# A change to a kernel

A Trainium2 kernel in Tile for eight cores. Each change is traced through the code before it is run; then its result is given, and at the end why.

## The inputs

From the reference program:

~~~python
kernel_name = 'mk_xattn_ffn_d1_seqx_r4_17b2b6'
~~~

The reference program's inputs, by name, type and shape, before any split over the cores:

~~~text
x: bfloat16 [1, 2048, 256]
ctx_1024: bfloat16 [1, 1601, 256]
L0_xattn_w1: bfloat16 [256, 1024]
L0_xattn_b1: bfloat16 [1024]
L0_xattn_w2: bfloat16 [1024, 256]
L0_xattn_b2: bfloat16 [256]
L0_xattn_g1: bfloat16 [256]
L0_xattn_beta1: bfloat16 [256]
L0_xattn_g2: bfloat16 [256]
L0_xattn_beta2: bfloat16 [256]
L0_xattn_g3: bfloat16 [256]
L0_xattn_beta3: bfloat16 [256]
L0_ffn_wg: bfloat16 [8, 256]
L0_ffn_w1: bfloat16 [8, 512, 256]
L0_ffn_w3: bfloat16 [8, 512, 256]
L0_ffn_w2: bfloat16 [8, 256, 512]
~~~

## The kernel

This version passes the check below.

~~~python
import numpy as np
import ml_dtypes
import concourse.bass as bass
import concourse.tile as tile
from concourse import mybir
BF = mybir.dt.bfloat16
F32 = mybir.dt.float32
ACTF = mybir.ActivationFunctionType
ALU = mybir.AluOpType
AX = mybir.AxisListType
EPS = 1e-5
NEG = -30000.0
def input_shard_spec():
    return {}
def kernel(tc: tile.TileContext, ins: dict, outs: list) -> None:
    nc = tc.nc
    out = outs[0]
    x = ins["x"][0, :, :]
    ctx = ins["ctx_1024"][0, :, :]
    P = 128
    D = 256
    NK = 16
    NC = 13
    NTANH = 4
    pp = np.arange(128)[None, :, None]
    qq = 8 * np.arange(16)[None, None, :] + np.arange(8)[:, None, None]
    diag_np = np.where(pp <= qq, 0.0, NEG).astype(ml_dtypes.bfloat16)
    diag_d = nc.inline_tensor(diag_np, name="diagmask")
    identf_d = nc.inline_tensor(np.eye(128).astype(np.float32), name="identity32")
    ident_d = nc.inline_tensor(np.eye(128).astype(ml_dtypes.bfloat16), name="identity")
    pid_s = nc.sync.partition_id()
    pid_g = nc.gpsimd.partition_id()
    from contextlib import ExitStack
    es = ExitStack()
    with es:
        const = es.enter_context(tc.tile_pool(name="const", bufs=1))
        work = es.enter_context(tc.tile_pool(name="work", bufs=3))
        small = es.enter_context(tc.tile_pool(name="small", bufs=6))
        psS = es.enter_context(tc.tile_pool(name="psS", bufs=6, space=bass.MemoryType.PSUM))
        psO = es.enter_context(tc.tile_pool(name="psO", bufs=1, space=bass.MemoryType.PSUM))
        psT = es.enter_context(tc.tile_pool(name="psT", bufs=1, space=bass.MemoryType.PSUM))
        nc.scalar.preload_act_table_set("natural_log_exp_and_others")
        ident = const.tile([P, P], BF, name="ident")
        nc.gpsimd.dma_start(out=ident[:], in_=ident_d[:, :])
        dmask = const.tile([P, 16], BF, name="dmask")
        nc.gpsimd.dma_start(out=dmask[:], in_=diag_d[bass.ds(pid_g, 1), :, :].rearrange("c p i -> p (c i)"))
        xq = const.tile([P, 2, D], BF, name="xq")
        nc.sync.dma_start(
            out=xq[:],
            in_=x.rearrange("(t p c) d -> p t c d", c=8, p=P)[:, :, bass.ds(pid_s, 1), :].rearrange("p t c d -> p t (c d)"),
        )
        xk = const.tile([P, NK, D], BF, name="xk")
        for g in range(4):
            nc.sync.dma_start(out=xk[:, 4 * g:4 * g + 4, :], in_=x[512 * g:512 * g + 512, :].rearrange("(j p) d -> p j d", p=P))
        vecs = const.tile([16, P], BF, name="vecs")
        for r, nme, n in ((0, "L0_xattn_g1", 2), (2, "L0_xattn_beta1", 2), (4, "L0_xattn_g2", 2), (6, "L0_xattn_beta2", 2), (8, "L0_xattn_b1", 8)):
            nc.sync.dma_start(out=vecs[r:r + n, :], in_=ins[nme][:].rearrange("(r p) -> r p", p=P))
        wgn = const.tile([8, D], BF, name="wgn")
        nc.sync.dma_start(out=wgn[:], in_=ins["L0_ffn_wg"][:, :])
        identf = const.tile([P, P], F32, name="identf")
        nc.sync.dma_start(out=identf[:], in_=identf_d[:, :])
        rows = {}
        for nme in ("L0_xattn_g1", "L0_xattn_beta1", "L0_xattn_g2", "L0_xattn_beta2", "L0_xattn_b2", "L0_xattn_g3", "L0_xattn_beta3"):
            tt = const.tile([P, D], BF, name="row_" + nme[9:])
            nc.sync.dma_start(out=tt[:], in_=ins[nme][:][None, :].to_broadcast([P, D]))
            rows[nme[9:]] = tt
        ones = const.tile([P, 512], BF, name="ones")
        nc.vector.memset(ones[:], 1.0)
        epst = const.tile([P, 1], F32, name="epst")
        nc.vector.memset(epst[:], EPS)
        mhalf = const.tile([P, 1], F32, name="mhalf")
        nc.vector.memset(mhalf[:], -0.5)
        warm = psO.tile([P, 512], F32, name="o")
        for i in range(14):
            nc.tensor.matmul(warm[:], lhsT=ones[:, 0:P], rhs=ones[:], start=True, stop=True)
        mask = const.tile([P, 9 * P], BF, name="mask")
        nc.gpsimd.memset(mask[:, 0:1024], 0.0)
        for jj in range(1, 8):
            nc.gpsimd.memset(mask[:, 128 * jj:128 * jj + 16 * jj], NEG)
        nc.gpsimd.tensor_copy(
            out=mask[:].rearrange("p (a b) -> p a b", b=144)[:, :, 0:16],
            in_=dmask[:, None, :].to_broadcast([P, 8, 16]),
        )
        yv = const.tile([P, NK, D + 2], BF, name="yv")
        nc.vector.memset(yv[:, :, D:D + 1], 1.0)
        cv = const.tile([P, NC, D + 2], BF, name="cv")
        nc.vector.memset(cv[:, :, D:D + 1], 1.0)
        def stats(src, n):
            mv = small.tile([P, n, 2], F32, name="mv%d" % n)
            for j in range(n):
                st = small.tile([P, 6], F32, name="bst")
                nc.vector.bn_stats(out=st[:], in_=src(j))
                nc.vector.bn_aggr(out=mv[:, j, :], in_=st[:])
            rstd = small.tile([P, n, 1], F32, name="rstd%d" % n)
            nc.scalar.activation(rstd[:], mv[:, :, 1:2], ACTF.Ln, bias=epst[:])
            nc.scalar.activation(rstd[:], rstd[:], ACTF.Exp, scale=-0.5)
            return mv, rstd
        def normalize(dst, src, mv, rstd, j):
            nc.vector.tensor_scalar(out=dst, in0=src, scalar1=mv[:, j, 0:1], scalar2=rstd[:, j, :], op0=ALU.subtract, op1=ALU.mult)
        yf = const.tile([P, 2, D], F32, name="yf")
        yq = const.tile([P, 2, D], BF, name="yq")
        dl = const.tile([P, 2, D], BF, name="dl")
        sd = const.tile([P, 2, 1], F32, name="sd")
        junk = const.tile([P, D], BF, name="junk")
        yqT = const.tile([P, 2, 2, P], BF, name="yqT")
        def query(t):
            mv, rs = stats(lambda j: xq[:, t, :], 1)
            normalize(yq[:, t, :], xq[:, t, :], mv, rs, 0)
            pq = psT.tile([P, 2, P], BF, name="pst")
            for k in range(2):
                nc.tensor.transpose(pq[:, k, :], yq[:, t, k * P:(k + 1) * P], ident[:])
            nc.vector.tensor_scalar_mul(yqT[:, t, :, :], pq[:], 1.0 / 16.0)
            return mv, rs
        def query_low(t, mv, rs):
            nc.gpsimd.tensor_scalar(out=yf[:, t, :], in0=xq[:, t, :], scalar1=mv[:, 0, 0:1], scalar2=rs[:, 0, :], op0=ALU.subtract, op1=ALU.mult)
            nc.gpsimd.tensor_sub(dl[:, t, :], yf[:, t, :], yq[:, t, :])
            nc.scalar.activation(junk[:], yq[:, t, :], ACTF.Square, scale=0.25, accum_out=sd[:, t, :])
        yT = const.tile([P, NK, 2, P], BF, name="yT")
        def keys(g):
            mv, rs = stats(lambda j: xk[:, 4 * g + j, :], 4)
            nb = small.tile([P, 4, 1], F32, name="nb")
            nc.vector.scalar_tensor_tensor(out=nb[:], in0=mv[:, :, 0:1], scalar=-1.0, in1=rs[:], op0=ALU.mult, op1=ALU.mult)
            for j in range(4):
                dst = yv[:, 4 * g + j, 0:D]
                src = xk[:, 4 * g + j, :]
                if j == 1:
                    nc.gpsimd.tensor_scalar(out=dst, in0=src, scalar1=rs[:, j, :], scalar2=nb[:, j, :], op0=ALU.mult, op1=ALU.add)
                elif j == 3 and g < 2:
                    normalize(dst, src, mv, rs, j)
                elif j == 3:
                    nc.gpsimd.tensor_scalar(out=dst, in0=src, scalar1=rs[:, j, :], scalar2=nb[:, j, :], op0=ALU.mult, op1=ALU.add)
                else:
                    nc.scalar.activation(dst, src, ACTF.Identity, bias=nb[:, j, :], scale=rs[:, j, :])
            for h in range(2):
                pt = psS.tile([P, 2, 2, P], BF, name="s")
                for j in range(2):
                    for k in range(2):
                        nc.tensor.transpose(pt[:, j, k, :], yv[:, 4 * g + 2 * h + j, k * P:(k + 1) * P], ident[:])
                dst = yT[:, 4 * g + 2 * h:4 * g + 2 * h + 2, :, :]
                if h == 1:
                    nc.scalar.copy(dst, pt[:])
                else:
                    nc.vector.tensor_copy(dst, pt[:])
            return rs
        ct = const.tile([P, 2, 1664], BF, name="ct")
        nc.sync.dma_start_transpose(out=ct[:, :, 0:800], in_=ctx[0:800, :])
        nc.sync.dma_start_transpose(out=ct[:, :, 800:1600], in_=ctx[800:1600, :])
        nc.sync.dma_start(out=cv[:, 0:12, 0:D], in_=ctx[0:1536, :].rearrange("(j p) d -> p j d", p=P))
        nc.sync.dma_start(out=cv[0:65, 12, 0:D], in_=ctx[1536:1601, :])
        wf1 = const.tile([P, 2, 1024], BF, name="wf1")
        nc.sync.dma_start(out=wf1[:], in_=ins["L0_xattn_w1"][:, :].rearrange("(k p) f -> p k f", p=P))
        wf2 = const.tile([P, 8, D], BF, name="wf2")
        nc.sync.dma_start(out=wf2[:], in_=ins["L0_xattn_w2"][:, :].rearrange("(k p) d -> p k d", p=P))
        w1t = const.tile([P, 8, 2, 512], BF, name="w1t")
        w3t = const.tile([P, 8, 2, 512], BF, name="w3t")
        w2t = const.tile([P, 8, 4, 256], BF, name="w2t")
        for e in range(8):
            nc.sync.dma_start_transpose(out=w1t[:, e, :, :], in_=ins["L0_ffn_w1"][e, :, :])
            nc.sync.dma_start_transpose(out=w3t[:, e, :, :], in_=ins["L0_ffn_w3"][e, :, :])
            nc.sync.dma_start_transpose(out=w2t[:, e, :, :], in_=ins["L0_ffn_w2"][e, :, :])
        ctail = const.tile([P, 2, 65], BF, name="ctail")
        def ctx_tail():
            pc = psT.tile([P, 2, 66], BF, name="pst")
            for k in range(2):
                nc.tensor.transpose(pc[:, k, 0:65], cv[0:65, 12, k * P:(k + 1) * P], ident[0:65, 0:65])
            nc.vector.tensor_copy(ctail[:], pc[:, :, 0:65])
        class Att:
            def __init__(self, qT, kT, vals, tiles, masked, own=None):
                self.qT, self.kT, self.vals, self.tiles, self.masked, self.own = qT, kT, vals, tiles, masked, own
                self.banks = [tiles[i:i + 4] for i in range(0, len(tiles), 4)]
                self.S = []
                self.run = None
            def scores(self):
                for bk in self.banks:
                    s = psS.tile([P, 4, P], F32, name="s")
                    self.S.append(s)
                    first = True
                    jj0 = self.masked(bk[0][0])
                    if jj0 is not None:
                        nc.tensor.matmul(s[:].rearrange("p a b -> p (a b)"), lhsT=ident[:], rhs=mask[:, 128 * jj0:128 * jj0 + 512], start=True, stop=False)
                        first = False
                    for i, (j, w) in enumerate(bk):
                        jj = self.masked(j)
                        lo = 0 if jj is None else 16 * jj
                        for k in range(2):
                            nc.tensor.matmul(s[0:w, i, lo:P], lhsT=self.kT(j, k), rhs=self.qT(k)[:, lo:P], start=first, stop=(i == len(bk) - 1 and k == 1))
                            first = False
                    w0 = bk[0][1]
                    n = len(bk)
                    mx = work.tile([P, P], BF, name="mx")
                    if w0 < P:
                        run = self.run
                        nc.vector.tensor_max(run[0:w0, :], s[0:w0, 0, :], run[0:w0, :])
                        continue
                    nc.vector.tensor_reduce(out=mx[:], in_=s[:, 0:n, :].rearrange("p k q -> p q k"), axis=AX.X, op=ALU.max)
                    if self.run is None:
                        self.run = mx
                    else:
                        r2 = work.tile([P, P], BF, name="run")
                        nc.vector.tensor_max(r2[:], self.run[:], mx[:])
                        self.run = r2
            def maxes(self):
                pm = psT.tile([P, P], BF, name="pst")
                nc.tensor.transpose(pm[:], self.run[:], ident[:])
                nm = small.tile([P, 1], F32, name="nm")
                nc.vector.tensor_reduce(out=nm[:], in_=pm[:], axis=AX.X, op=ALU.max, negate=True)
                dg = work.tile([P, P], BF, name="dg")
                nc.vector.tensor_scalar_mul(dg[:], ident[:], nm[:])
                if self.own is not None:
                    nmb = small.tile([P, 1], BF, name="nmb")
                    pd = small.tile([P, 1], F32, name="pd")
                    nc.scalar.activation(pd[:], self.own[0], ACTF.Exp, bias=nm[:])
                    dp = work.tile([P, P], BF, name="dp")
                    nc.vector.tensor_scalar_mul(dp[:], ident[:], pd[:])
                self.p = []
                for b, bk in enumerate(self.banks):
                    w0 = bk[0][1]
                    n = len(bk)
                    s = self.S[b]
                    nc.tensor.matmul(s[0:w0, 0:n, :], lhsT=ones[:, 0:w0], rhs=dg[:, None, :].to_broadcast([P, n, P]), start=False, stop=True, skip_group_check=True)
                    p = work.tile([P, 4, P], BF, name="p", bufs=9)
                    nc.scalar.activation(p[0:w0, 0:n, :], s[0:w0, 0:n, :], ACTF.Exp)
                    self.p.append(p)
                O = psO.tile([P, D + 1], F32, name="o")
                idx = 0
                last = len(self.tiles) - 1
                for b, bk in enumerate(self.banks):
                    for i, (j, w) in enumerate(bk):
                        nc.tensor.matmul(O[:], lhsT=self.p[b][0:w, i, :], rhs=self.vals(j)[0:w, 0:D + 1], start=(idx == 0), stop=(idx == last))
                        if idx == 0 and self.own is not None:
                            nc.tensor.matmul(O[:, 0:D], lhsT=dp[:], rhs=self.own[1], start=False, stop=False, skip_group_check=True)
                        idx += 1
                return O
        def residual(O, res):
            ri = small.tile([P, 1], F32, name="ri")
            nc.vector.reciprocal(ri[:], O[:, D:D + 1])
            r = work.tile([P, D], F32, name="r")
            nc.vector.scalar_tensor_tensor(out=r[:], in0=O[:, 0:D], scalar=ri[:], in1=res, op0=ALU.mult, op1=ALU.add)
            return r
        def lnorm(r, name, pool=True):
            if pool:
                st = small.tile([P, 6], F32, name="bst")
                nc.vector.bn_stats(out=st[:], in_=r[:])
                mv = small.tile([P, 1, 2], F32, name="mvp")
                nc.vector.bn_aggr(out=mv[:, 0, :], in_=st[:])
                ve = small.tile([P, 1], F32, name="ve")
                nc.vector.tensor_scalar_add(ve[:], mv[:, 0, 1:2], EPS)
                rs = small.tile([P, 1, 1], F32, name="rsp")
                nc.gpsimd.tensor_tensor(out=rs[:, 0, :], in0=ve[:], in1=mhalf[:], op=ALU.pow)
            else:
                mv, rs = stats(lambda j: r[:], 1)
            n = work.tile([P, D], F32, name=name)
            normalize(n[:], r[:], mv, rs, 0)
            return n
        def transposed(n, dst, scale, bias):
            pt = psT.tile([P, 2, P], F32, name="pst")
            for k in range(2):
                nc.tensor.transpose(pt[:, k, :], n[:, k * P:(k + 1) * P], identf[:])
            for k in range(2):
                if scale is None:
                    nc.vector.tensor_copy(dst[:, k, :], pt[:, k, :])
                else:
                    nc.vector.tensor_scalar(out=dst[:, k, :], in0=pt[:, k, :], scalar1=scale(k), scalar2=bias(k), op0=ALU.mult, op1=ALU.add)
        def self_att(t):
            if t == 0:
                tl = [(j, P) for j in range(8)]
                mk = lambda j: j
            else:
                tl = [(j, P) for j in range(16)]
                mk = lambda j: j - 8 if j >= 8 else None
            return Att(lambda k: yqT[:, t, k, :], lambda j, k: yT[:, j, k, :], lambda j: yv[:, j, :], tl, mk, own=(sd[:, t, :], dl[:, t, :]))
        def ln1(t, O):
            r = residual(O, yf[:, t, :])
            n1 = lnorm(r, "n1")
            dst = work.tile([P, 2, P], BF, name="q2T")
            transposed(n1, dst, lambda k: g16[:, 0, k:k + 1], lambda k: g16[:, 1, k:k + 1])
            y1 = work.tile([P, D], F32, name="y1")
            nc.gpsimd.tensor_mul(y1[:], n1[:], rows["g1"][:])
            nc.gpsimd.tensor_add(y1[:], y1[:], rows["beta1"][:])
            return dst, y1
        y2T = const.tile([P, 2, 2, P], BF, name="y2T")
        ctl = [(j, P) for j in range(12)] + [(12, 65)]
        def cross_att(q2T):
            return Att(
                lambda k: q2T[:, k, :],
                lambda j, k: ct[:, k, j * P:(j + 1) * P] if j < 12 else ctail[:, k, :],
                lambda j: cv[:, j, :], ctl, lambda j: None)
        def ln2(t, O, y1):
            r = residual(O, y1[:])
            n2 = lnorm(r, "n2")
            transposed(n2, y2T[:, :, t, :], lambda k: cols[:, 4 + k:5 + k], lambda k: cols[:, 6 + k:7 + k])
            y2 = work.tile([P, D], F32, name="y2")
            nc.gpsimd.tensor_mul(y2[:], n2[:], rows["g2"][:])
            nc.gpsimd.tensor_add(y2[:], y2[:], rows["beta2"][:])
            nc.gpsimd.tensor_add(y2[:], y2[:], rows["b2"][:])
            return y2
        hT = const.tile([P, 2, 8, P], BF, name="hT")
        x1 = const.tile([P, 2, D], F32, name="x1")
        xb = const.tile([P, 2, D], F32, name="xb")
        xnTf = const.tile([P, 2, 2, P], F32, name="xnTf")
        xnT = const.tile([P, 2, 2, P], BF, name="xnT")
        we = const.tile([P, 2, 8], F32, name="we")
        def ffn(t, y2):
            for h in range(2):
                ph = psS.tile([P, 4, P], F32, name="s")
                for i in range(4):
                    f = 4 * h + i
                    for k in range(2):
                        nc.tensor.matmul(ph[:, i, :], lhsT=wf1[:, k, f * P:(f + 1) * P], rhs=y2T[:, k, t, :], start=(i == 0 and k == 0), stop=(i == 3 and k == 1))
                for i in range(4):
                    f = 4 * h + i
                    if i % 2 == 0:
                        nc.scalar.activation(hT[:, t, f, :], ph[:, i, :], ACTF.Relu, bias=cols[:, 8 + f:9 + f])
                    else:
                        nc.vector.tensor_scalar(out=hT[:, t, f, :], in0=ph[:, i, :], scalar1=cols[:, 8 + f:9 + f], scalar2=0.0, op0=ALU.add, op1=ALU.max)
            F = psO.tile([P, D + 1], F32, name="o")
            for f in range(8):
                nc.tensor.matmul(F[:, 0:D], lhsT=hT[:, t, f, :], rhs=wf2[:, f, :], start=(f == 0), stop=(f == 7))
            r = work.tile([P, D], F32, name="r")
            nc.vector.tensor_add(r[:], F[:, 0:D], y2[:])
            return r
        def ln34(t, r):
            nc.gpsimd.tensor_add(xb[:, t, :], xq[:, t, :], rows["beta3"][:])
            n3 = lnorm(r, "n3", True)
            t3 = work.tile([P, D], F32, name="t3")
            nc.vector.tensor_mul(t3[:], n3[:], rows["g3"][:])
            nc.vector.tensor_add(x1[:, t, :], t3[:], xb[:, t, :])
            n4 = lnorm(x1[:, t, :], "n4", True)
            pt = psT.tile([P, 2, P], F32, name="pst")
            for k in range(2):
                nc.tensor.transpose(pt[:, k, :], n4[:, k * P:(k + 1) * P], identf[:])
            nc.vector.tensor_copy(xnT[:, t, :, :], pt[:])
            nc.scalar.copy(xnTf[:, t, :, :], pt[:])
        mine = const.tile([P, 2, D], BF, name="mine")
        every = [const.tile([P, 8, D], BF, name="every%d" % t) for t in range(2)]
        ov = out[0, :, :].rearrange("(t p c) d -> p t c d", c=8, p=P)
        def router(t):
            pl = psT.tile([P, 8], F32, name="pst")
            for k in range(2):
                nc.tensor.matmul(pl[:], lhsT=xnTf[:, t, k, :], rhs=wgT[:, k, :], start=(k == 0), stop=(k == 1))
            lg = small.tile([P, 8], F32, name="lg")
            nc.vector.tensor_copy(lg[:], pl[:])
            mx8 = small.tile([P, 8], F32, name="mx8")
            nc.vector.max(mx8[:], lg[:])
            df = small.tile([P, 1], F32, name="df")
            nc.vector.tensor_sub(df[:], mx8[:, 0:1], mx8[:, 1:2])
            th = small.tile([P, 1], F32, name="th")
            nc.scalar.activation(th[:], df[:], ACTF.Tanh, scale=0.5)
            w2 = small.tile([P, 1], F32, name="w2")
            nc.vector.tensor_scalar(out=w2[:], in0=th[:], scalar1=-0.5, scalar2=0.5, op0=ALU.mult, op1=ALU.add)
            wa = small.tile([P, 8], F32, name="wa")
            nc.vector.tensor_scalar(out=wa[:], in0=lg[:], scalar1=mx8[:, 1:2], scalar2=w2[:], op0=ALU.is_ge, op1=ALU.mult)
            wb = small.tile([P, 8], F32, name="wb")
            nc.vector.tensor_scalar(out=wb[:], in0=lg[:], scalar1=mx8[:, 0:1], scalar2=th[:], op0=ALU.is_ge, op1=ALU.mult)
            nc.vector.tensor_add(we[:, t, :], wa[:], wb[:])
            if t == 0:
                nc.vector.tensor_scalar_mul(we[:, 0, 0:NTANH], we[:, 0, 0:NTANH], 0.5)
        def up(t, e):
            p1 = psS.tile([P, 4, P], F32, name="s")
            p3 = psS.tile([P, 4, P], F32, name="s")
            for pp_, wt in ((p1, w1t), (p3, w3t)):
                for i in range(4):
                    for k in range(2):
                        nc.tensor.matmul(pp_[:, i, :], lhsT=wt[:, e, k, i * P:(i + 1) * P], rhs=xnT[:, t, k, :], start=(i == 0 and k == 0), stop=(i == 3 and k == 1))
            gT = work.tile([P, 4, P], BF, name="gT")
            gf = gT[:].rearrange("p a b -> p (a b)")
            p1f = p1[:].rearrange("p a b -> p (a b)")
            p3f = p3[:].rearrange("p a b -> p (a b)")
            if t == 0 and e < NTANH:
                th = work.tile([P, 4 * P], F32, name="thf")
                nc.scalar.activation(th[:], p1f, ACTF.Tanh, scale=0.5)
                u = work.tile([P, 4 * P], F32, name="u")
                nc.vector.scalar_tensor_tensor(out=u[:], in0=th[:], scalar=1.0, in1=p1f, op0=ALU.add, op1=ALU.mult)
                nc.vector.tensor_mul(gf, u[:], p3f)
            else:
                s1 = work.tile([P, 4 * P], BF, name="s1")
                nc.scalar.activation(s1[:], p1f, ACTF.Silu)
                nc.vector.tensor_mul(gf, p3f, s1[:])
            return gT
        def down(t, e, gT):
            py = psS.tile([P, 512], F32, name="s")
            for i in range(4):
                nc.tensor.matmul(py[:, 0:D], lhsT=gT[:, i, :], rhs=w2t[:, e, i, :], start=(i == 0), stop=(i == 3))
            last = e == 7
            nc.vector.scalar_tensor_tensor(out=mine[:, t, :] if last else x1[:, t, :], in0=py[:, 0:D], scalar=we[:, t, e:e + 1], in1=x1[:, t, :], op0=ALU.mult, op1=ALU.add)
        def send(t):
            with tc.collective(replica_groups=[list(range(8))], shared_outs=[every[t][:]], sems=1) as cc:
                (recv,) = cc.sems
                cc.remote_dma_broadcast_einops(every[t][:], mine[:, t, :], remote_sem=recv, repeat="R p f -> S p R f")
                cc.wait_inc(recv, 16, acquire=[every[t][:]])
            nc.sync.dma_start(out=ov[:, t, :, :], in_=every[t][:])
        mv0, rs0 = query(0)
        keys(0)
        rl = keys(1)
        a0 = self_att(0)
        a0.scores()
        query_low(0, mv0, rs0)
        O = a0.maxes()
        pv = psT.tile([P, 16], BF, name="pst")
        nc.tensor.transpose(pv[:], vecs[:], ident[0:16, 0:16])
        cols = const.tile([P, 16], F32, name="cols")
        nc.vector.tensor_copy(cols[:], pv[:, 0:16])
        g16 = const.tile([P, 2, 2], F32, name="g16")
        nc.vector.tensor_scalar_mul(g16[:].rearrange("p a b -> p (a b)"), cols[:, 0:4], 1.0 / 16.0)
        wgT = const.tile([P, 2, 8], F32, name="wgT")
        pw = psT.tile([P, 2, 8], BF, name="pst")
        for k in range(2):
            nc.tensor.transpose(pw[:, k, :], wgn[:, k * P:(k + 1) * P], ident[0:8, 0:8])
        nc.vector.tensor_copy(wgT[:], pw[:])
        q20, y10 = ln1(0, O)
        ctx_tail()
        c0 = cross_att(q20)
        c0.scores()
        O = c0.maxes()
        y20 = ln2(0, O, y10)
        ln34(0, ffn(0, y20))
        mv1, rs1 = query(1)
        keys(2)
        rl = keys(3)
        tht = small.tile([P, 1], F32, name="tht")
        nc.scalar.activation(tht[:], rl[:, 0, :], ACTF.Tanh)
        a1 = self_att(1)
        a1.scores()
        query_low(1, mv1, rs1)
        O = a1.maxes()
        q21, y11 = ln1(1, O)
        c1 = cross_att(q21)
        c1.scores()
        O = c1.maxes()
        y21 = ln2(1, O, y11)
        ln34(1, ffn(1, y21))
        pend = None
        for t in range(2):
            for e in range(8):
                gT = up(t, e)
                if e == 0:
                    router(t)
                if pend is not None:
                    down(*pend)
                    if pend[1] == 7:
                        send(pend[0])
                pend = (t, e, gT)
        down(*pend)
        send(1)
~~~

## The check

Each version is built for the chip and then run in the instruction-level simulator with its race detector on. The run must end, and the outputs must be finite and agree with the reference within bounds. A version can fail by a data race, a semaphore race, a deadlock, NaN or inf, wrong values, a read of memory that it has not written, or a refusal by the build. The simulator fills memory that was never written with NaN and refuses most reads of bytes that still belong to an earlier tile. Tile gives a tile its slot at its first write; tiles of one tag take their slots in the order in which the code first writes them, while other ready work may be reordered; a deadlock over slots is found when the kernel is built.

## Change 1, to the kernel above

~~~diff
--- before.py
+++ after.py
@@ -21,7 +21,6 @@
     D = 256
     NK = 16
     NC = 13
-    NTANH = 4
     pp = np.arange(128)[None, :, None]
     qq = 8 * np.arange(16)[None, None, :] + np.arange(8)[:, None, None]
     diag_np = np.where(pp <= qq, 0.0, NEG).astype(ml_dtypes.bfloat16)
@@ -36,8 +35,8 @@
         const = es.enter_context(tc.tile_pool(name="const", bufs=1))
         work = es.enter_context(tc.tile_pool(name="work", bufs=3))
         small = es.enter_context(tc.tile_pool(name="small", bufs=6))
-        psS = es.enter_context(tc.tile_pool(name="psS", bufs=6, space=bass.MemoryType.PSUM))
-        psO = es.enter_context(tc.tile_pool(name="psO", bufs=1, space=bass.MemoryType.PSUM))
+        psS = es.enter_context(tc.tile_pool(name="psS", bufs=5, space=bass.MemoryType.PSUM))
+        psO = es.enter_context(tc.tile_pool(name="psO", bufs=2, space=bass.MemoryType.PSUM))
         psT = es.enter_context(tc.tile_pool(name="psT", bufs=1, space=bass.MemoryType.PSUM))
         nc.scalar.preload_act_table_set("natural_log_exp_and_others")
         ident = const.tile([P, P], BF, name="ident")
@@ -85,13 +84,19 @@
         nc.vector.memset(yv[:, :, D:D + 1], 1.0)
         cv = const.tile([P, NC, D + 2], BF, name="cv")
         nc.vector.memset(cv[:, :, D:D + 1], 1.0)
+        count = [0]
+        class Unique:
+            def tile(self, shape, dtype, name):
+                count[0] += 1
+                return const.tile(shape, dtype, name="%s_%d" % (name, count[0]))
+        one = Unique()
         def stats(src, n):
-            mv = small.tile([P, n, 2], F32, name="mv%d" % n)
+            mv = one.tile([P, n, 2], F32, name="mv%d" % n)
             for j in range(n):
-                st = small.tile([P, 6], F32, name="bst")
+                st = one.tile([P, 6], F32, name="bst")
                 nc.vector.bn_stats(out=st[:], in_=src(j))
                 nc.vector.bn_aggr(out=mv[:, j, :], in_=st[:])
-            rstd = small.tile([P, n, 1], F32, name="rstd%d" % n)
+            rstd = one.tile([P, n, 1], F32, name="rstd%d" % n)
             nc.scalar.activation(rstd[:], mv[:, :, 1:2], ACTF.Ln, bias=epst[:])
             nc.scalar.activation(rstd[:], rstd[:], ACTF.Exp, scale=-0.5)
             return mv, rstd
@@ -118,7 +123,7 @@
         yT = const.tile([P, NK, 2, P], BF, name="yT")
         def keys(g):
             mv, rs = stats(lambda j: xk[:, 4 * g + j, :], 4)
-            nb = small.tile([P, 4, 1], F32, name="nb")
+            nb = one.tile([P, 4, 1], F32, name="nb")
             nc.vector.scalar_tensor_tensor(out=nb[:], in0=mv[:, :, 0:1], scalar=-1.0, in1=rs[:], op0=ALU.mult, op1=ALU.mult)
             for j in range(4):
                 dst = yv[:, 4 * g + j, 0:D]
@@ -187,30 +192,29 @@
                             first = False
                     w0 = bk[0][1]
                     n = len(bk)
-                    mx = work.tile([P, P], BF, name="mx")
                     if w0 < P:
                         run = self.run
                         nc.vector.tensor_max(run[0:w0, :], s[0:w0, 0, :], run[0:w0, :])
                         continue
+                    mx = one.tile([P, P], BF, name="mx")
                     nc.vector.tensor_reduce(out=mx[:], in_=s[:, 0:n, :].rearrange("p k q -> p q k"), axis=AX.X, op=ALU.max)
                     if self.run is None:
                         self.run = mx
                     else:
-                        r2 = work.tile([P, P], BF, name="run")
+                        r2 = one.tile([P, P], BF, name="run")
                         nc.vector.tensor_max(r2[:], self.run[:], mx[:])
                         self.run = r2
             def maxes(self):
                 pm = psT.tile([P, P], BF, name="pst")
                 nc.tensor.transpose(pm[:], self.run[:], ident[:])
-                nm = small.tile([P, 1], F32, name="nm")
+                nm = one.tile([P, 1], F32, name="nm")
                 nc.vector.tensor_reduce(out=nm[:], in_=pm[:], axis=AX.X, op=ALU.max, negate=True)
-                dg = work.tile([P, P], BF, name="dg")
+                dg = one.tile([P, P], BF, name="dg")
                 nc.vector.tensor_scalar_mul(dg[:], ident[:], nm[:])
                 if self.own is not None:
-                    nmb = small.tile([P, 1], BF, name="nmb")
-                    pd = small.tile([P, 1], F32, name="pd")
+                    pd = one.tile([P, 1], F32, name="pd")
                     nc.scalar.activation(pd[:], self.own[0], ACTF.Exp, bias=nm[:])
-                    dp = work.tile([P, P], BF, name="dp")
+                    dp = one.tile([P, P], BF, name="dp")
                     nc.vector.tensor_scalar_mul(dp[:], ident[:], pd[:])
                 self.p = []
                 for b, bk in enumerate(self.banks):
@@ -218,38 +222,38 @@
                     n = len(bk)
                     s = self.S[b]
                     nc.tensor.matmul(s[0:w0, 0:n, :], lhsT=ones[:, 0:w0], rhs=dg[:, None, :].to_broadcast([P, n, P]), start=False, stop=True, skip_group_check=True)
-                    p = work.tile([P, 4, P], BF, name="p", bufs=9)
+                    p = one.tile([P, 4, P], BF, name="p")
                     nc.scalar.activation(p[0:w0, 0:n, :], s[0:w0, 0:n, :], ACTF.Exp)
                     self.p.append(p)
-                O = psO.tile([P, D + 1], F32, name="o")
+                O = psO.tile([P, 512], F32, name="o")
                 idx = 0
                 last = len(self.tiles) - 1
                 for b, bk in enumerate(self.banks):
                     for i, (j, w) in enumerate(bk):
-                        nc.tensor.matmul(O[:], lhsT=self.p[b][0:w, i, :], rhs=self.vals(j)[0:w, 0:D + 1], start=(idx == 0), stop=(idx == last))
+                        nc.tensor.matmul(O[:, 0:D + 1], lhsT=self.p[b][0:w, i, :], rhs=self.vals(j)[0:w, 0:D + 1], start=(idx == 0), stop=(idx == last))
                         if idx == 0 and self.own is not None:
                             nc.tensor.matmul(O[:, 0:D], lhsT=dp[:], rhs=self.own[1], start=False, stop=False, skip_group_check=True)
                         idx += 1
                 return O
         def residual(O, res):
-            ri = small.tile([P, 1], F32, name="ri")
+            ri = one.tile([P, 1], F32, name="ri")
             nc.vector.reciprocal(ri[:], O[:, D:D + 1])
-            r = work.tile([P, D], F32, name="r")
+            r = one.tile([P, D], F32, name="r")
             nc.vector.scalar_tensor_tensor(out=r[:], in0=O[:, 0:D], scalar=ri[:], in1=res, op0=ALU.mult, op1=ALU.add)
             return r
         def lnorm(r, name, pool=True):
             if pool:
-                st = small.tile([P, 6], F32, name="bst")
+                st = one.tile([P, 6], F32, name="bst")
                 nc.vector.bn_stats(out=st[:], in_=r[:])
-                mv = small.tile([P, 1, 2], F32, name="mvp")
+                mv = one.tile([P, 1, 2], F32, name="mvp")
                 nc.vector.bn_aggr(out=mv[:, 0, :], in_=st[:])
-                ve = small.tile([P, 1], F32, name="ve")
+                ve = one.tile([P, 1], F32, name="ve")
                 nc.vector.tensor_scalar_add(ve[:], mv[:, 0, 1:2], EPS)
-                rs = small.tile([P, 1, 1], F32, name="rsp")
+                rs = one.tile([P, 1, 1], F32, name="rsp")
                 nc.gpsimd.tensor_tensor(out=rs[:, 0, :], in0=ve[:], in1=mhalf[:], op=ALU.pow)
             else:
                 mv, rs = stats(lambda j: r[:], 1)
-            n = work.tile([P, D], F32, name=name)
+            n = one.tile([P, D], F32, name=name)
             normalize(n[:], r[:], mv, rs, 0)
             return n
         def transposed(n, dst, scale, bias):
@@ -272,9 +276,9 @@
         def ln1(t, O):
             r = residual(O, yf[:, t, :])
             n1 = lnorm(r, "n1")
-            dst = work.tile([P, 2, P], BF, name="q2T")
+            dst = one.tile([P, 2, P], BF, name="q2T")
             transposed(n1, dst, lambda k: g16[:, 0, k:k + 1], lambda k: g16[:, 1, k:k + 1])
-            y1 = work.tile([P, D], F32, name="y1")
+            y1 = one.tile([P, D], F32, name="y1")
             nc.gpsimd.tensor_mul(y1[:], n1[:], rows["g1"][:])
             nc.gpsimd.tensor_add(y1[:], y1[:], rows["beta1"][:])
             return dst, y1
@@ -289,7 +293,7 @@
             r = residual(O, y1[:])
             n2 = lnorm(r, "n2")
             transposed(n2, y2T[:, :, t, :], lambda k: cols[:, 4 + k:5 + k], lambda k: cols[:, 6 + k:7 + k])
-            y2 = work.tile([P, D], F32, name="y2")
+            y2 = one.tile([P, D], F32, name="y2")
             nc.gpsimd.tensor_mul(y2[:], n2[:], rows["g2"][:])
             nc.gpsimd.tensor_add(y2[:], y2[:], rows["beta2"][:])
             nc.gpsimd.tensor_add(y2[:], y2[:], rows["b2"][:])
@@ -302,7 +306,7 @@
         we = const.tile([P, 2, 8], F32, name="we")
         def ffn(t, y2):
             for h in range(2):
-                ph = psS.tile([P, 4, P], F32, name="s")
+                ph = psO.tile([P, 4, P], F32, name="o")
                 for i in range(4):
                     f = 4 * h + i
                     for k in range(2):
@@ -313,16 +317,16 @@
                         nc.scalar.activation(hT[:, t, f, :], ph[:, i, :], ACTF.Relu, bias=cols[:, 8 + f:9 + f])
                     else:
                         nc.vector.tensor_scalar(out=hT[:, t, f, :], in0=ph[:, i, :], scalar1=cols[:, 8 + f:9 + f], scalar2=0.0, op0=ALU.add, op1=ALU.max)
-            F = psO.tile([P, D + 1], F32, name="o")
+            F = psO.tile([P, 512], F32, name="o")
             for f in range(8):
                 nc.tensor.matmul(F[:, 0:D], lhsT=hT[:, t, f, :], rhs=wf2[:, f, :], start=(f == 0), stop=(f == 7))
-            r = work.tile([P, D], F32, name="r")
+            r = one.tile([P, D], F32, name="r")
             nc.vector.tensor_add(r[:], F[:, 0:D], y2[:])
             return r
         def ln34(t, r):
             nc.gpsimd.tensor_add(xb[:, t, :], xq[:, t, :], rows["beta3"][:])
             n3 = lnorm(r, "n3", True)
-            t3 = work.tile([P, D], F32, name="t3")
+            t3 = one.tile([P, D], F32, name="t3")
             nc.vector.tensor_mul(t3[:], n3[:], rows["g3"][:])
             nc.vector.tensor_add(x1[:, t, :], t3[:], xb[:, t, :])
             n4 = lnorm(x1[:, t, :], "n4", True)
@@ -338,23 +342,21 @@
             pl = psT.tile([P, 8], F32, name="pst")
             for k in range(2):
                 nc.tensor.matmul(pl[:], lhsT=xnTf[:, t, k, :], rhs=wgT[:, k, :], start=(k == 0), stop=(k == 1))
-            lg = small.tile([P, 8], F32, name="lg")
+            lg = one.tile([P, 8], F32, name="lg")
             nc.vector.tensor_copy(lg[:], pl[:])
-            mx8 = small.tile([P, 8], F32, name="mx8")
+            mx8 = one.tile([P, 8], F32, name="mx8")
             nc.vector.max(mx8[:], lg[:])
-            df = small.tile([P, 1], F32, name="df")
+            df = one.tile([P, 1], F32, name="df")
             nc.vector.tensor_sub(df[:], mx8[:, 0:1], mx8[:, 1:2])
-            th = small.tile([P, 1], F32, name="th")
+            th = one.tile([P, 1], F32, name="th")
             nc.scalar.activation(th[:], df[:], ACTF.Tanh, scale=0.5)
-            w2 = small.tile([P, 1], F32, name="w2")
+            w2 = one.tile([P, 1], F32, name="w2")
             nc.vector.tensor_scalar(out=w2[:], in0=th[:], scalar1=-0.5, scalar2=0.5, op0=ALU.mult, op1=ALU.add)
-            wa = small.tile([P, 8], F32, name="wa")
+            wa = one.tile([P, 8], F32, name="wa")
             nc.vector.tensor_scalar(out=wa[:], in0=lg[:], scalar1=mx8[:, 1:2], scalar2=w2[:], op0=ALU.is_ge, op1=ALU.mult)
-            wb = small.tile([P, 8], F32, name="wb")
+            wb = one.tile([P, 8], F32, name="wb")
             nc.vector.tensor_scalar(out=wb[:], in0=lg[:], scalar1=mx8[:, 0:1], scalar2=th[:], op0=ALU.is_ge, op1=ALU.mult)
             nc.vector.tensor_add(we[:, t, :], wa[:], wb[:])
-            if t == 0:
-                nc.vector.tensor_scalar_mul(we[:, 0, 0:NTANH], we[:, 0, 0:NTANH], 0.5)
         def up(t, e):
             p1 = psS.tile([P, 4, P], F32, name="s")
             p3 = psS.tile([P, 4, P], F32, name="s")
@@ -366,16 +368,9 @@
             gf = gT[:].rearrange("p a b -> p (a b)")
             p1f = p1[:].rearrange("p a b -> p (a b)")
             p3f = p3[:].rearrange("p a b -> p (a b)")
-            if t == 0 and e < NTANH:
-                th = work.tile([P, 4 * P], F32, name="thf")
-                nc.scalar.activation(th[:], p1f, ACTF.Tanh, scale=0.5)
-                u = work.tile([P, 4 * P], F32, name="u")
-                nc.vector.scalar_tensor_tensor(out=u[:], in0=th[:], scalar=1.0, in1=p1f, op0=ALU.add, op1=ALU.mult)
-                nc.vector.tensor_mul(gf, u[:], p3f)
-            else:
-                s1 = work.tile([P, 4 * P], BF, name="s1")
-                nc.scalar.activation(s1[:], p1f, ACTF.Silu)
-                nc.vector.tensor_mul(gf, p3f, s1[:])
+            s1 = work.tile([P, 4 * P], BF, name="s1")
+            nc.scalar.activation(s1[:], p1f, ACTF.Silu)
+            nc.vector.tensor_mul(gf, p3f, s1[:])
             return gT
         def down(t, e, gT):
             py = psS.tile([P, 512], F32, name="s")
@@ -391,9 +386,10 @@
             nc.sync.dma_start(out=ov[:, t, :, :], in_=every[t][:])
         mv0, rs0 = query(0)
         keys(0)
-        rl = keys(1)
+        keys(1)
         a0 = self_att(0)
         a0.scores()
+        mv1, rs1 = query(1)
         query_low(0, mv0, rs0)
         O = a0.maxes()
         pv = psT.tile([P, 16], BF, name="pst")
@@ -407,34 +403,34 @@
         for k in range(2):
             nc.tensor.transpose(pw[:, k, :], wgn[:, k * P:(k + 1) * P], ident[0:8, 0:8])
         nc.vector.tensor_copy(wgT[:], pw[:])
-        q20, y10 = ln1(0, O)
-        ctx_tail()
-        c0 = cross_att(q20)
-        c0.scores()
-        O = c0.maxes()
-        y20 = ln2(0, O, y10)
-        ln34(0, ffn(0, y20))
-        mv1, rs1 = query(1)
         keys(2)
-        rl = keys(3)
-        tht = small.tile([P, 1], F32, name="tht")
-        nc.scalar.activation(tht[:], rl[:, 0, :], ACTF.Tanh)
+        keys(3)
         a1 = self_att(1)
         a1.scores()
         query_low(1, mv1, rs1)
+        ctx_tail()
+        q20, y10 = ln1(0, O)
+        c0 = cross_att(q20)
+        c0.scores()
         O = a1.maxes()
         q21, y11 = ln1(1, O)
+        O = c0.maxes()
+        y20 = ln2(0, O, y10)
         c1 = cross_att(q21)
         c1.scores()
+        r = ffn(0, y20)
         O = c1.maxes()
+        sil = one.tile([P, 1], F32, name="sil")
+        nc.scalar.activation(sil[:], c1.p[-1][:, 0, 0:1], ACTF.Silu)
+        ln34(0, r)
+        router(0)
         y21 = ln2(1, O, y11)
         ln34(1, ffn(1, y21))
+        router(1)
         pend = None
         for t in range(2):
             for e in range(8):
                 gT = up(t, e)
-                if e == 0:
-                    router(t)
                 if pend is not None:
                     down(*pend)
                     if pend[1] == 7:
~~~

### Trace

1. The diff in order.
 - `NTANH` goes.
 - `psS` drops from 6 to 5 slots and `psO` rises from 1 to 2.
 - A class `Unique` hands out `const` tiles under numbered names. It replaces `small` and most `work` tiles in stats, keys, scores, maxes, residual, lnorm, ln1, ln2, ffn, ln34 and router.
 - `mx` is created after the `continue`; `nmb` is dropped.
 - `O` and `F` become `[P, 512]`. `ph` moves from tag `s` to tag `o`.
 - The halving of `we` and the tanh branch of `up` are removed.
 - The order is now: query(1) before a0.maxes, keys(2) and keys(3) and a1.scores before ln1(0), c0.scores before a1.maxes, c1.scores before ffn(0). Both routers run before the expert loop. `tht` is replaced by `sil`, read from `c1.p[-1]`.

2. PSUM banks. The pools hold 5 + 2 + 1 = 8 slots, each padded to one bank. `[P, 512]` F32 and `[P, 4, P]` F32 are 2048 bytes, one bank exactly. The Trainium skill's PSUM page gives 8 banks of 2 KiB per partition, so the total fits with none spare.

3. SBUF space, per partition.
 - The existing `const` tiles total about 132,600 bytes. The three expert weights are 49,152, `xk`, `yv` and `yT` about 24,640, `every` 8,192.
 - New numbered tiles: `p` 2+4+4+4 = 14 × 1024 = 14,336; `mx` 2+4+3+3 = 12 × 256 = 3,072; `run` 1+3+2+2 = 8 × 256 = 2,048; normalized rows 8 × 1024; residual and ffn `r` 6 × 1024; `y1`, `y2`, `t3` 6 × 1024; the rest about 6 KiB. That is near 45,500.
 - `work` keeps `gT` and `s1`, 3 × 1024 each.
 - The sum is near 184,300 bytes against about 212,992 usable, some 28 KiB spare.

4. Do numbered names collide? `"%s_%d" % (name, count[0])` increments on every call, so each tile has its own name and slot. No tile under these names waits for a release, and none of their bytes are reused.

5. Can tag `s` deadlock with 5 slots?
 - a1 has 16 tiles, so 4 banks; they stay live until the Exp in a1.maxes. c0 has 13 tiles, so 4 banks as well, and c0.scores comes before a1.maxes in the code. c0's first `s` takes the fifth slot; its second needs a1's first to be released.
 - That release follows `nc.scalar.activation(p[0:w0, 0:n, :], s[0:w0, 0:n, :], ACTF.Exp)` in a1.maxes. What does that Exp need? `pm` from tag `pst`, `dg`, the bias matmul into a1's own `s`, and a numbered `p`. It takes no new `s`.
 - `pst` before `pm` was held by ln1(0)'s `pt`, whose evacuation needs only a0's `O`. Being ready, a1.maxes can be scheduled while c0's second bank waits.
 - c1.scores follows c0.maxes in the code, so its waits point backward. No cycle over `s`.

6. Tag `o`, 2 slots. Writes go warm, O(a0), O(a1), O(c0), ph, ph, F, O(c1), ph, ph, F.
 - O(a1) needs warm's slot; O(c0) needs O(a0), which ln1(0) reads and frees.
 - The first `ph` needs O(a1), read by ln1(1), earlier in the code. The second needs O(c0), read by ln2(0), which also produces `y2T`.
 - F needs the first `ph`, freed by the Relu pieces. O(c1) needs the second.
 Every dependency points to earlier code.

7. Tag `pst`, 1 slot: pq(0), pq(1), pm(a0), pv, pw, pc, pt of ln1(0), pm(a1), pt of ln1(1), pm(c0), pt of ln2(0), pm(c1), pt of ln34(0), pl(0), and so on. pm(c0) needs c0.scores complete, which needs a1's Exps, which need pm(a1), earlier in this list. Consistent.

8. Operands of wider `O`. The group writes `O[:, 0:D + 1]`; residual reads columns 0..255 and `O[:, D:D + 1]`, column 256. Columns 257..511 are unread. F is written and read at 0..255.

9. Moved reads. `keys` no longer has its return used. `g16`, `cols` and `wgT` are built before ln1(0) and router(0). `ctail` is written by ctx_tail before c0.scores. yq, yf, dl, sd for t = 1 are separate slices. `r = ffn(0, y20)` survives to `ln34(0, r)`. router(t) runs after ln34(t) writes `xnTf`, and `we` is complete before `down`.

10. Removed halving and tanh branch. tanh(x/2)+1 times x is 2·silu(x), and the 0.5 on `we` compensated. Both leave together; the Silu path needs neither. Values agree.

11. `mx` after the `continue`: for the 65-row bank no `mx` was written. `run[0:w0, :]` is updated in place on rows 0..64, with rows 65..127 written by the earlier `tensor_max`.

12. `nc.scalar.activation(sil[:], c1.p[-1][:, 0, 0:1], ACTF.Silu)`. Which tile is `c1.p[-1]`?
 - `ctl = [(j, P) for j in range(12)] + [(12, 65)]` cut in fours gives banks of 4, 4, 4 and 1. The last bank is `[(12, 65)]`, so w0 = 65 and n = 1.
 - Its writer is `nc.scalar.activation(p[0:w0, 0:n, :], ...)`, i.e. `p[0:65, 0:1, :]`. Partitions 65..127 get no write there.
 - The new read takes `[:, 0, 0:1]`, all 128 partitions. Is there another writer? `p = one.tile([P, 4, P], BF, name="p")` is unique to this bank, no memset touches it, and the only other reader uses `self.p[b][0:w, i, :]` with w = 65.
 - No earlier tile shared those bytes, since `const` slots are never recycled under numbered names. So 63 partitions hold memory never written, which the simulator fills with NaN.

13. Does `sil` being unused rescue it? The activation is still issued and still reads the 63 elements. Nothing consumes `sil`, so NaN would not reach an output; the read itself is the fault.

14. `send` and `down` are unchanged: one collective per t, `mine[:, t, :]` written at e = 7 before it.

15. Weighing. The slot reordering, space and value paths close. The access in step 12 reads 63 unwritten partitions on every schedule, and it comes before any output. The forecast is that the run fails at the `sil` activation as a read of unwritten memory; being named NaN instead is the lesser possibility.

Verdict before the run: it reads memory that it has not written, or goes out of bounds (chance of passing: 4 in 100).

### Result

The version read memory that it had not written, or went out of bounds.

~~~text
concourse.bass_interp.WorkerFailure: Worker process crashed during simulation: 1 (exit code 1), 2 (exit code 1), 3 (exit code 1), 4 (exit code 1), 5 (exit code 1), 6 (exit code 1), 7 (exit code 1), 8 (exit code 1)
Worker 1 raised RuntimeError: Attempt to read data for sbuf tensor p_107_802 (id: 159) accessed memory that's partially uninitialized
(The other workers' errors are in this exception's `raised`, and on stderr.)
~~~

## Trying a fix

Step 12 found this fault. The message's p_107 is the last bank's `p` in `c1.maxes()`: 107 is its place in the count kept by `Unique`, and 65 rows of it are written. The repair bounds the `sil` activation to those rows, on both operands.

~~~diff
--- before.py
+++ after.py
@@ -422,5 +422,5 @@
         O = c1.maxes()
         sil = one.tile([P, 1], F32, name="sil")
-        nc.scalar.activation(sil[:], c1.p[-1][:, 0, 0:1], ACTF.Silu)
+        nc.scalar.activation(sil[0:65, :], c1.p[-1][0:65, 0, 0:1], ACTF.Silu)
         ln34(0, r)
         router(0)
~~~

The Exp of `c1`'s last bank writes rows 0..64 of column 0, exactly what the patched activation reads, so its data dependency remains and no unwritten byte is touched. Nothing reads `sil`, so its unwritten rows do no harm. No tile, slot or byte is added. What remains is a fault behind the first: the expert loop and both sends had perhaps not run yet, though five `s` slots cover the three tiles that `up` and `down` need together. Chance of passing: 93 in 100.

The patched version passed the check.

The pass confirms that the read past row 64 was the fault and that no second one hid behind it in the simulator; the patched version was not run on a chip. The patch cures the fault and gives up nothing: `sil` stays behind the last Exp. Reading all rows of `c1.p[-2]` would also be a defined read, but would leave the activation free to run before that Exp.

## Why change 1 failed

The rule is the stated check's: a version can fail by a read of memory that it has not written, and this activation's read does, whatever becomes of the result. Before the change the reads of a `p` tile in `maxes` stayed inside `0:w`, and the side activation `tht` read `rl[:, 0, :]`, whose 128 rows are all written.

Only the checker objects: no printed line reads `sil`, and each partition of the activation is separate, so stale bytes on a chip would reach no output (not run).

The trace in hindsight. The forecast was right, and step 12 decided it; step 13 correctly adds that the unread result does not excuse the read. The wording in step 5 that the evacuation of `pt` "needs only a0's `O`" is too narrow, since `residual` also reads `yf` and the evacuation reads `g16`, both made by earlier code, so the conclusion stands. The recount agrees: 14 `p` tiles, 8 PSUM banks, about 184,300 bytes. The patched version differs from the failing one only in the `sil` line, so its pass settles, for the simulator, the doubts over space, slots, moved reads and the dropped tanh branch in steps 2 to 11.

To carry over. When an added instruction reads all partitions of a tile, even only for a side purpose, compare its partition range with what that tile's writer fills, above all for the short last bank of a list. An unused result does not exempt the read.
